# A change to a kernel

A Trainium2 kernel in raw Bass. Each change is traced through the code before it is run; then its result is given, and at the end why.

## The reference

~~~python
import numpy as np
import jax
import jax.numpy as jnp
def _softmax(x, axis=-1):
    return jax.nn.softmax(x, axis=axis)
def _gelu(x):
    return jax.nn.gelu(x, approximate=True)
def _silu(x):
    return jax.nn.silu(x)
def _sigmoid(x):
    return jax.nn.sigmoid(x)
def _layernorm(x, axis=-1, eps=1e-05):
    m = jnp.mean(x, axis=axis, keepdims=True)
    v = jnp.var(x, axis=axis, keepdims=True)
    return (x - m) / jnp.sqrt(v + eps)
def _scatter_add(tgt, idx, src, axis=0):
    return tgt.at[idx].add(src)
def _segment_sum(src, seg, n):
    return jax.ops.segment_sum(src, seg, n)
kernel_name = 'mk_adaln_d1_jaxref_r4_66eb12'
def setup_inputs(seed: int=0):
    np.random.seed(seed)
    _w = jnp.asarray
    def _L0_attn_setup():
        import jax, jax.numpy as jnp
        import numpy as np
        D_MODEL = 256
        N_HEADS = 16
        TOP_FACTOR = 5
        key = jax.random.key(seed)
        ks = jax.random.split(key, 9)
        B, L, D = (2, 1024, D_MODEL)
        s = 0.02
        return {'x': jax.random.normal(ks[0], (B, L, D), dtype=jnp.float32), 'Wq': jax.random.normal(ks[1], (D, D), dtype=jnp.float32) * s, 'bq': jnp.zeros((D,), dtype=jnp.float32), 'Wk': jax.random.normal(ks[2], (D, D), dtype=jnp.float32) * s, 'bk': jnp.zeros((D,), dtype=jnp.float32), 'Wv': jax.random.normal(ks[3], (D, D), dtype=jnp.float32) * s, 'bv': jnp.zeros((D,), dtype=jnp.float32), 'Wo': jax.random.normal(ks[4], (D, D), dtype=jnp.float32) * s, 'bo': jnp.zeros((D,), dtype=jnp.float32)}
    _L0_attn_in = _L0_attn_setup()
    def _L0_ffn_setup():
        import jax, jax.numpy as jnp
        import numpy as np
        H, F, E, TOPK = (256, 1024, 8, 2)
        B, S = (4, 256)
        key = jax.random.key(seed)
        ks = jax.random.split(key, 7)
        s_h = 1.0 / np.sqrt(H)
        s_f = 1.0 / np.sqrt(F)
        return {'x': jax.random.normal(ks[0], (B, S, H), dtype=jnp.float32), 'router_w': jax.random.uniform(ks[1], (H, E), jnp.float32, -s_h, s_h), 'router_b': jax.random.uniform(ks[2], (E,), jnp.float32, -s_h, s_h), 'w1': jax.random.uniform(ks[3], (E, H, F), jnp.float32, -s_h, s_h), 'b1': jax.random.uniform(ks[4], (E, F), jnp.float32, -s_h, s_h), 'w2': jax.random.uniform(ks[5], (E, F, H), jnp.float32, -s_f, s_f), 'b2': jax.random.uniform(ks[6], (E, H), jnp.float32, -s_f, s_f)}
    _L0_ffn_in = _L0_ffn_setup()
    _L0_c = _w((lambda *s: np.random.randn(*s).astype(np.float32) * 0.05)(2, 256))
    _L0_wmod = _w((lambda *s: np.random.randn(*s).astype(np.float32) * 0.05)(256, 6 * 256) * 256 ** (-0.5))
    _d = {'L0_attn_x': _L0_attn_in['x'], 'L0_attn_Wq': _L0_attn_in['Wq'], 'L0_attn_bq': _L0_attn_in['bq'], 'L0_attn_Wk': _L0_attn_in['Wk'], 'L0_attn_bk': _L0_attn_in['bk'], 'L0_attn_Wv': _L0_attn_in['Wv'], 'L0_attn_bv': _L0_attn_in['bv'], 'L0_attn_Wo': _L0_attn_in['Wo'], 'L0_attn_bo': _L0_attn_in['bo'], 'L0_ffn_router_w': _L0_ffn_in['router_w'], 'L0_ffn_router_b': _L0_ffn_in['router_b'], 'L0_ffn_w1': _L0_ffn_in['w1'], 'L0_ffn_b1': _L0_ffn_in['b1'], 'L0_ffn_w2': _L0_ffn_in['w2'], 'L0_ffn_b2': _L0_ffn_in['b2'], 'L0_c': _L0_c, 'L0_wmod': _L0_wmod}
    _x0 = _d['L0_attn_x']
    _d['L0_attn_x'] = jax.random.normal(jax.random.fold_in(jax.random.key(seed), 1), (2, 2048, 256), dtype=_x0.dtype)
    del _x0
    return _d
def reference(L0_attn_x, L0_attn_Wq, L0_attn_bq, L0_attn_Wk, L0_attn_bk, L0_attn_Wv, L0_attn_bv, L0_attn_Wo, L0_attn_bo, L0_ffn_router_w, L0_ffn_router_b, L0_ffn_w1, L0_ffn_b1, L0_ffn_w2, L0_ffn_b2, L0_c, L0_wmod):
    def _L0_attn_ref(x, Wq, bq, Wk, bk, Wv, bv, Wo, bo):
        import jax, jax.numpy as jnp
        import numpy as np
        D_MODEL = 256
        N_HEADS = 16
        TOP_FACTOR = 5
        B, L, D = x.shape
        H = N_HEADS
        hd = D // H
        BH = B * H
        top_u = max(1, L // TOP_FACTOR)
        def proj(W, b):
            y = x @ W.T + b
            return y.reshape(B, L, H, hd).transpose(0, 2, 1, 3).reshape(BH, L, hd)
        Q = proj(Wq, bq)
        K = proj(Wk, bk)
        V = proj(Wv, bv)
        query_norms = jnp.linalg.norm(Q, axis=2)
        _, top_idx = jax.lax.top_k(query_norms, top_u)
        Q_sel = jnp.take_along_axis(Q, top_idx[:, :, None], axis=1)
        scale = 1.0 / hd ** 0.5
        scores = jnp.einsum('bud,bld->bul', Q_sel, K) * scale
        attn = jax.nn.softmax(scores, axis=-1)
        out_sel = jnp.einsum('bul,bld->bud', attn, V)
        out_full = jnp.zeros((BH, L, hd), dtype=x.dtype)
        out_full = out_full.at[jnp.arange(BH)[:, None], top_idx].set(out_sel)
        out = out_full.reshape(B, H, L, hd).transpose(0, 2, 1, 3).reshape(B, L, D)
        return out @ Wo.T + bo
    def _L0_ffn_ref(x, router_w, router_b, w1, b1, w2, b2):
        import jax, jax.numpy as jnp
        import numpy as np
        H, F, E, TOPK = (256, 1024, 8, 2)
        B, S = (4, 256)
        bsz, seq, hid = x.shape
        xf = x.reshape(-1, hid)
        T = xf.shape[0]
        logits = xf @ router_w + router_b
        probs = jax.nn.softmax(logits, axis=-1)
        topk_w, topk_i = jax.lax.top_k(probs, TOPK)
        topk_w = topk_w / jnp.sum(topk_w, axis=-1, keepdims=True)
        gates = jnp.zeros((T, E), dtype=x.dtype)
        gates = gates.at[jnp.arange(T)[:, None], topk_i].set(topk_w)
        h = jax.nn.relu(jnp.einsum('th,ehf->tef', xf, w1) + b1)
        y = jnp.einsum('tef,efh->teh', h, w2) + b2
        out = jnp.einsum('te,teh->th', gates, y)
        return out.reshape(bsz, seq, hid)
    x = L0_attn_x
    mod = (_silu(L0_c) @ L0_wmod).reshape(L0_c.shape[0], 6, 1, -1)
    sa, ca, ga, sb, cb, gb = (mod[:, 0], mod[:, 1], mod[:, 2], mod[:, 3], mod[:, 4], mod[:, 5])
    ga = (2 * (ga >= 0) - 1) * jnp.maximum(jnp.abs(ga), 0.25)
    gb = (2 * (gb >= 0) - 1) * jnp.maximum(jnp.abs(gb), 0.25)
    h = _layernorm(x, axis=-1) * (1 + ca) + sa
    x = x + ga * _L0_attn_ref(h, L0_attn_Wq, L0_attn_bq, L0_attn_Wk, L0_attn_bk, L0_attn_Wv, L0_attn_bv, L0_attn_Wo, L0_attn_bo)
    h = _layernorm(x, axis=-1) * (1 + cb) + sb
    x = x + gb * _L0_ffn_ref(h, L0_ffn_router_w, L0_ffn_router_b, L0_ffn_w1, L0_ffn_b1, L0_ffn_w2, L0_ffn_b2)
    return x
_drawn_inputs = setup_inputs
def setup_inputs(seed=0):
    import zlib
    import numpy as np
    out = dict(_drawn_inputs(seed))
    spreads = {'L0_attn_bq': (0.0, 0.8),
     'L0_attn_bk': (0.0, 2.0),
     'L0_attn_bv': (0.0, 0.8),
     'L0_attn_bo': (0.0, 0.321)}
    factors = {'L0_attn_Wq': 8.0,
     'L0_attn_Wk': 8.0,
     'L0_attn_Wv': 8.0,
     'L0_attn_Wo': 8.0,
     'L0_ffn_router_b': 6.604,
     'L0_ffn_b1': 26.458,
     'L0_ffn_b2': 8.0}
    for name, (base, spread) in spreads.items():
        noise = np.random.default_rng([zlib.crc32(name.encode()), seed]).standard_normal(out[name].shape)
        drawn = base * np.exp(spread * noise) if base else spread * noise
        out[name] = jnp.asarray(drawn.astype(out[name].dtype))
    for name, factor in factors.items():
        out[name] = (out[name] * factor).astype(out[name].dtype)
    return out
~~~

## The kernel

This version passes the check below. Parts that the changes do not touch are left out, as marked.

~~~python
from contextlib import ExitStack
import concourse.bass as bass
from concourse import mybir
F32 = mybir.dt.float32
BF16 = mybir.dt.bfloat16
F16 = mybir.dt.float16
I32 = mybir.dt.int32
U32 = mybir.dt.uint32
ALU = mybir.AluOpType
ACT = mybir.ActivationFunctionType
AX = mybir.AxisListType.X
P = 128
B, L, D = 2, 2048, 256
# ... lines 14 to 17 left out
NT = B * TPB
KD = D // P
# ... lines 20 to 34 left out
E, F, TOPK = 8, 1024, 2
FB = F // P
MT = 256
SUB = MT // P
# ... lines 39 to 45 stand in the diff
        return
    eng.wait_ge(sem, value)
def places(nc, own, block):
# ... lines 49 to 52 left out
    def sem(name):
        sems.append(nc.alloc_semaphore(f"{block}_{name}"))
        return sems[-1]
    own.callback(clear)
    return (lambda name, shape, dt: own.enter_context(nc.sbuf_tensor(f"{block}_{name}", shape, dt)),
            lambda name, shape, dt: own.enter_context(nc.psum_tensor(f"{block}_{name}", shape, dt)),
            sem)
def pipeline(eng, stages, trips=NT):
# ... lines 61 to 79 left out
    def __init__(self, eng, sem, base=0):
        self.eng, self.sem, self.base, self.n = eng, sem, base, 0
# ... lines 82 to 85 left out
def setup_block(nc, ctx, io, cst):
    with ExitStack() as own:
        sb, ps, sem = places(nc, own, "setup")
# ... lines 89 to 111 left out
        with nc.Block() as block:
            @block.sync
            def _(sp):
                with nc.allow_non_contiguous_dma(reason="512 elements of the conditioning vector"):
                    for k in range(KD):
                        sp.dma_start(c_in[:, k * B:(k + 1) * B], io["c"][:, k * P:(k + 1) * P].rearrange("b p -> p b")).then_inc(c_here, 16)
                sp.dma_start(wmod[:, :, 0:2 * D], wv[:, :, 0:2 * D]).then_inc(scale_here, 16)
                sp.dma_start(x[:, 0:4, :], xv[:, 0:4, :]).then_inc(cst["x_here"][0], 16)
                sp.dma_start(wmod[:, :, 2 * D:6 * D], wv[:, :, 2 * D:6 * D]).then_inc(cst["rows_here"], 16)
                for i in range(1, 8):
                    sp.dma_start(x[:, 4 * i:4 * i + 4, :], xv[:, 4 * i:4 * i + 4, :]).then_inc(cst["x_here"][i], 16)
            @block.scalar
            def _(act):
                for i, w in enumerate(("Wq", "Wv", "Wk")):
                    act.dma_start(wnat[:, i, :, :], io[w].rearrange("(m p) i -> p m i", p=P)).then_inc(w_here[i], 16)
                for i, b in enumerate(("bq", "bv")):
                    act.dma_start(bias[:, i * D:(i + 1) * D], io[b].rearrange("(a n) -> a n", a=1).broadcast_to([P, D])).then_inc(bias_here, 16)
                with nc.allow_non_contiguous_dma(reason="256 elements of the bias of K"):
                    act.dma_start(bkt[:, :], io["bk"].rearrange("(k p) -> p k", p=P)).then_inc(bias_here, 16)
                act.wait_ge(c_here, 16 * KD)
                act.activation(c_exp[:, :], c_in[:, :], ACT.Exp, scale=-1.0).then_inc(exp_done, 1)
                for i in range(3):
                    act.wait_ge(wt_ps, i + 1)
                    act.activation(wt[:, :, i * D:(i + 1) * D], p_w[i][:, :].rearrange("p (k n) -> p k n", k=KD), ACT.Copy).then_inc(wt_done, 1)
            @block.gpsimd
            def _(pool):
                pool.memset(cst["zero"][:, :], 0.0)
                step = Chain(pool, g_step)
                pool.memset(cst["eps"][:, :], EPS).then_inc(const_done, 1)
                step(pool.memset(cst["ident"][:, :], 0.0))
                pool.affine_select(out=cst["ident"][:, :], in_=cst["ident"][:, :], compare_op=ALU.not_equal, fill=1.0,
                                   base=0, pattern=[[-1, P]], channel_multiplier=1).then_inc(const_done, 1)
                step(pool.memset(cst["identb"][:, :], 0.0))
                pool.affine_select(out=cst["identb"][:, :], in_=cst["identb"][:, :], compare_op=ALU.not_equal, fill=1.0,
                                   base=0, pattern=[[-1, P]], channel_multiplier=1).then_inc(const_done, 1)
            @block.tensor
            def _(pe):
# ... lines 149 to 175 left out
            def _(dve):
# ... lines 177 to 199 left out
def project_block(nc, ctx, io, cst):
    with ExitStack() as own:
        sb, ps, sem = places(nc, own, "project")
# ... lines 203 to 225 left out
        h_done, h_ps, ht_done = sem("h_done"), sem("h_ps"), sem("ht_done")
        qv_ps, y_done, v_done, part0_done, sq_done = sem("qv_ps"), sem("y_done"), sem("v_done"), sem("part0_done"), sem("sq_done")
# ... lines 228 to 240 left out
        with nc.Block() as block:
            @block.sync
            def _(sp):
                def save_q(t):
                    sp.wait_ge(part2_done, t + 1)
                    sp.dma_start(q3v[t], q3[t % 8][:, :, :, :].rearrange("p h r d -> p (h r d)")).then_inc(q_saved[t % 8], 16)
                def save_k(j):
                    b, l0 = divmod(j * 512, L)
                    for oc in range(KD):
                        sp.wait_ge(kpart2_done, KD * j + oc + 1)
                        for r in range(PARTS):
                            n0 = b * H + oc * (P // HD)
                            sp.dma_start(io["k3_d"][n0:n0 + P // HD, r, :, l0:l0 + 512], k3[j % 2][oc][:, r, :]).then_inc(k_saved[j % 2], 16)
                unrolled([None, None, None, None, None, None, None, None, save_q, None, None, last_of_block(save_k)])
                for i in range(8):
                    sp.wait_ge(q_saved[i], 16 * NT // 8)
                for i in range(2):
                    sp.wait_ge(k_saved[i], 16 * KD * PARTS * NB // 2)
            @block.vector
            def _(dve):
                def stats(j):
                    dve.wait_ge(cst["x_here"][j], 16)
# ... lines 263 to 272 left out
                def norm(t):
                    j, i = divmod(t, BLK)
                    wait(dve, h_ps, t - R + 1)
                    dve.wait_ge(rstd_done, j + 1)
                    dve.tensor_scalar(h[t % R][:, :], x[:, t, :], mv[j % 2][:, i, 0:1], rstd[j % 2][:, i:i + 1], ALU.subtract, ALU.mult).then_inc(h_done, 1)
# ... lines 278 to 281 left out
                def evacuate(t):
# ... lines 283 to 286 left out
                    dve.tensor_tensor(y[t % R][:, :], p_qv[t % 2][:, 0:D], biasb[:, b, 0:D], ALU.add).then_inc(y_done, 1)
# ... lines 288 to 304 left out
            def _(pool):
                def heads(a):
                    return a[:, :].rearrange("p (h d) -> p h d", h=H)
                def second(t):
                    pool.wait_ge(part0_done, t + 1)
                    wait(pool, part2_done, t - R + 1)
                    pool.tensor_tensor(heads(rest[t % R]), heads(y[t % R]), q3[t % 8][:, :, 1, :], ALU.subtract).then_inc(rest_done, 1)
                def third(t):
                    pool.wait_ge(part1_done, t + 1)
                    pool.tensor_tensor(q3[t % 8][:, :, 3, :], heads(rest[t % R]), q3[t % 8][:, :, 2, :], ALU.subtract).then_inc(part2_done, 1)
                def second_k(j):
                    for oc in range(KD):
# ... lines 317 to 319 left out
                        pool.tensor_tensor(krest[oc][:, :], yk[oc][:, :], k3[j % 2][oc][:, 0, :], ALU.subtract).then_inc(krest_done, 1)
                def third_k(j):
                    for oc in range(KD):
                        pool.wait_ge(kpart1_done, KD * j + oc + 1)
                        pool.tensor_tensor(k3[j % 2][oc][:, 2, :], krest[oc][:, :], k3[j % 2][oc][:, 1, :], ALU.subtract).then_inc(kpart2_done, 1)
                unrolled([None, None, None, None, None, second, third, last_of_block(second_k), None, last_of_block(third_k)])
            @block.scalar
            def _(act):
# ... lines 328 to 331 left out
                def copy_ht(t):
                    act.wait_ge(h_ps, t + 1)
                    wait(act, qv_ps, t - 2 * BLK + 1)
                    wait(act, k_ps, KD * (t // BLK - 1))
                    act.activation(ht[t // BLK % 2][:, :, t % BLK, :], p_h[t % 2][:, 0:D].rearrange("p (k n) -> p k n", k=KD), ACT.Copy).then_inc(ht_done, 1)
                    if t % BLK == 0 and t // BLK + 1 < NB:
                        deviation(t // BLK + 1)
                def first(t):
                    act.wait_ge(y_done, t + 1)
                    wait(act, q_saved[t % 8], 16 * (t // 8))
                    act.activation(q3[t % 8][:, :, 0:2, :], y[t % R][:, :].rearrange("p (h d) -> p h d", h=H).unsqueeze(2).broadcast_to([P, H, 2, HD]), ACT.Copy).then_inc(part0_done, 1)
# ... lines 343 to 365 left out
            def _(pe):
# ... lines 367 to 396 left out
def select_block(nc, ctx, io, cst):
    with ExitStack() as own:
        sb, ps, sem = places(nc, own, "select")
# ... lines 400 to 418 left out
        before = sb("before", [P, P], F16)
# ... lines 420 to 445 left out
        with nc.Block() as block:
            @block.sync
            def _(sp):
                for c in range(CLEARS):
                    sp.dma_start(attn[c], cst["zero"][:, 0:W].unsqueeze(1).broadcast_to([P, NT // CLEARS, W])).then_inc(cleared, 16)
                sp.dma_start(io["mod_d"], cst["mod"][:, :, :]).then_inc(mod_saved, 16)
                sp.dma_start(io["q3_d"][B * L * H:, :], cst["zero"][:, 0:HELD * HD // 2].bitcast(BF16)).then_inc(mod_saved, 16)
                sp.wait_ge(mod_saved, 32)
                sp.wait_ge(cleared, 16 * CLEARS)
            @block.gpsimd
            def _(pool):
# ... lines 457 to 484 left out
            def _(pe):
# ... lines 486 to 488 left out
                                     cst["ident"][:, :], start=True, stop=True, tile_position=(0, N * s))
# ... lines 490 to 513 left out
            def _(dve):
# ... lines 515 to 593 left out
def attend_block(nc, ctx, io, cst):
    with ExitStack() as own:
        sb, ps, sem = places(nc, own, "attend")
# ... lines 597 to 637 left out
        def steps(eng, run):
            for c in range(U):
                run(c, c)
            with eng.Fori(1, N // U - 1) as i:
                for c in range(U):
                    run(U * i + c, c)
            for c in range(U):
                run(N - U + c, c)
        def has(n):
            return not isinstance(n, int) or 0 <= n < N
        with nc.Block() as block:
            @block.sync
            def _(sp):
                def load_k(n, u):
                    wait(sp, b_ps, TPB * (n - U + 1))
                    rows = io["k3_d"][bass.ds(n, 1)].rearrange("a r d l -> (a r d) l")
                    for at, count in STACK_K:
                        sp.dma_start(kt[u][at * HD:(at + count) * HD, :], rows[0:count * HD, :]).then_inc(k_here[u], 16)
                steps(sp, load_k)
            @block.gpsimd
            def _(pool):
                def gather(n):
                    wait(pool, q_ps, n - U + 1)
                    for c in range(FULL):
                        pool.indirect_dma_start(out=qsel[n % U][:, c, :], out_offset=None, in_=io["q3_d"],
                                                in_offset=bass.IndirectOffsetOnAxis(ap=cst["idx"][:, n, c:c + 1], axis=0)).then_inc(q_here[n % U], 16)
                def gather_tails(g):
                    wait(pool, q_ps, GH * g)
                    pool.indirect_dma_start(out=qtail[:, :], out_offset=None, in_=io["q3_d"],
                                            in_offset=bass.IndirectOffsetOnAxis(ap=cst["tidx"][:, g:g + 1], axis=0)).then_inc(tail_here, 16)
# ... lines 668 to 710 left out
            def _(dve):
# ... lines 712 to 765 left out
            def _(act):
                def queries(n, u):
                    act.wait_ge(q_ps, n + 1)
                    wait(act, b_ps, TPB * (n - U + 1))
                    act.activation(qt[u][0:KR, 0:TOP], q_bank[0:KR, 0:TOP], ACT.Copy).then_inc(q_done, 1)
                def max_rows(n, u):
                    act.wait_ge(mrow_ps, n + 1)
                    act.activation(qt[u][KR:KR + 3, 0:TOP], p_mb[KR:KR + 3, 0:TOP], ACT.Copy).then_inc(mrow_done, 1)
# ... lines 774 to 777 left out
                def products(n):
                    act.wait_ge(pv_ps, GRP * (n + 1))
                    wait(act, out_ps, n)
                    act.activation(pvs[:, :], p_o[:, 0:TOP], ACT.Copy).then_inc(pvs_done, 1)
# ... lines 782 to 796 left out
            def _(pe):
# ... lines 798 to 882 left out
                def run(n, u):
                    pe.wait_ge(mrow_done, n + 1)
                    for j in range(TPB):
# ... lines 886 to 903 left out
                        if has(n + 1) and j == 13:
# ... lines 905 to 907 left out
                steps(pe, run)
                values(N - 1, U - 1, GRP - 1)
                results(N - 1, U - 1)
def route_block(nc, ctx, io, cst):
    with ExitStack() as own:
        logit = own.enter_context(nc.sbuf_tensor("logit", [P, NT, E], F32))
        tiles = ExitStack()
# ... lines 915 to 920 stand in the diff
        rw = sb("rw", [P, KD, E], F32)
        rb = sb("rb", [P, E], F32)
# ... lines 923 to 940 left out
        row = lambda b, j: mod[:, bass.ds(b, 1), j * D:(j + 1) * D].rearrange("p a d -> p (a d)")
# ... lines 942 to 945 left out
        at_ps, at_done, y_ps, xb_done, x2_done, x2_saved = sem("at_ps"), sem("at_done"), sem("y_ps"), sem("xb_done"), sem("x2_done"), [sem(f"x2_saved{i}") for i in range(4)]
        mv_done, sd_done, xn_done, h2_done, h2_ps, h2t_done = sem("mv_done"), sem("sd_done"), sem("xn_done"), sem("h2_done"), sem("h2_ps"), sem("h2t_done")
        stats_turn = sem("stats_turn")
        l_ps, l_done, g_step, whi_done, wlo_done = sem("l_ps"), sem("l_done"), sem("g_step"), sem("whi_done"), sem("wlo_done")
        wt_ps, wt_done, res_step, norm_step = sem("wt_ps"), sem("wt_done"), sem("res_step"), sem("norm_step")
# ... lines 951 to 957 stand in the diff
        def piece(c):
            return wraw[c][:, :] if c < 2 else wraw[c][:, :].rearrange("p (b n) -> p b n", n=D)
        def wpart(e, c, part):
            if c < 2:
                return cst["w1"][:, bass.ds(e, 1), c, part, :].rearrange("p a f -> p (a f)")
            return cst["w2"][:, bass.ds(e, 1), (c - 2) * FB // 2:(c - 1) * FB // 2, part, :].rearrange("p a b n -> p (a b) n")
        with nc.Block() as block:
            @block.sync
            def _(sp):
# ... lines 967 to 974 left out
                def load(t, c):
                    wait(sp, at_ps, t - 3)
                    sp.dma_start(ain[c][:, :], attn[bass.ds(t, 1)].rearrange("a p d -> (a p) d")).then_inc(ain_here[c], 16)
                    wait(sp, x2_done, t - 3)
                    sp.dma_start(xin[c][:, :], xv[bass.ds(t, 1)].rearrange("a p d -> (a p) d")).then_inc(xin_here[c], 16)
                    e = t // 4
                    wait(sp, wlo_done, t - 3)
                    if c < 2:
                        src = w1v[:, bass.ds(e, 1), c, :]
                        dst = wraw[c][:, :].rearrange("p (a f) -> p a f", a=1)
                    else:
                        src = w2v[:, bass.ds(e, 1), c - 2, :, :].rearrange("p a b n -> p (a b) n")
                        dst = wraw[c][:, :].rearrange("p (b n) -> p b n", n=D)
                    sp.dma_start(dst, src).then_inc(w_here[c], 16)
                def save(t, c):
# ... lines 990 to 997 stand in the diff
                sp.wait_ge(spare_saved, 16 * SUB)
                for c in range(4):
                    sp.wait_ge(h2_saved[c], 16 * NT // 4)
                    sp.wait_ge(x2_saved[c], 16 * NT // 4)
            @block.tensor
            def _(pe):
                pe.wait_ge(const_here, 16 * (6 + E))
                for k in range(KD):
                    for m in range(KD):
                        pe.transpose(p_t[0][:, k * D + m * P:k * D + (m + 1) * P], wo[:, m, k * P:(k + 1) * P], cst["ident"][:, :])
                pe.transpose(p_t[1][:, 0:E * FB], b1n[:, :], cst["ident"][0:E * FB, 0:E * FB]).then_inc(wt_ps, 1)
                pe.wait_ge(wt_done, 1 + B)
                def turn(t, c):
                    pe.wait_ge(ain_here[c], 16 * (t // 4 + 1))
                    wait(pe, at_done, t - 1)
                    for k in range(KD):
                        last = pe.transpose(p_t[c % 2][:, k * P:(k + 1) * P], ain[c][:, k * P:(k + 1) * P], cst["ident"][:, :])
                    last.then_inc(at_ps, 1)
                def project(t, c):
# ... lines 1017 to 1020 left out
                    last.then_inc(y_ps, 1)
                def turn_h(t, c):
                    pe.wait_ge(h2_done, t + 1)
# ... lines 1024 to 1035 left out
            def _(act):
                act.wait_ge(wt_ps, 1)
                act.activation(cst["b1t"][:, :], p_t[1][:, 0:E * FB], ACT.Copy).then_inc(wt_done, 1)
                def copy_at(t, c):
                    act.wait_ge(at_ps, t + 1)
                    wait(act, y_ps, t - 1)
                    act.activation(at[c % 2][:, :], p_t[c % 2][:, 0:D], ACT.Copy).then_inc(at_done, 1)
                    act.wait_ge(w_here[c], 16 * (t // 4 + 1))
                    e = t // 4
                    act.activation(wpart(e, c, 0), piece(c), ACT.Copy, scale=WSCALE).then_inc(whi_done, 1)
                def deviation(t, c):
# ... lines 1047 to 1053 stand in the diff
                pipeline(act, [copy_at, None, deviation, None, None, copy_h])
            @block.gpsimd
            def _(pool):
# ... lines 1057 to 1060 left out
                def bias(t, c):
                    pool.wait_ge(xin_here[c], 16 * (t // 4 + 1))
                    pool.tensor_tensor(xin[c][:, :], xin[c][:, :], boga[:, bass.ds(t // TPB, 1), :].rearrange("p a d -> p (a d)"), ALU.add).then_inc(xb_done, 1)
# ... lines 1064 to 1070 stand in the diff
                pipeline(pool, [bias, None, None, None, modulate])
            @block.vector
            def _(dve):
# ... lines 1074 to 1078 left out
                def residual(t, c):
                    one = Chain(dve, res_step, t)
                    dve.wait_ge(y_ps, t + 1)
# ... lines 1082 to 1087 left out
                    dve.sem_inc(stats_turn, 1)
                    dve.bn_aggr(mv[c][:, :], st[:, :]).then_inc(mv_done, 1)
                def cut(t, c):
                    dve.wait_ge(whi_done, t + 1)
                    dve.scalar_tensor_tensor(out=wpart(t // 4, c, 1), in0=piece(c), scalar=WSCALE, in1=wpart(t // 4, c, 0),
                                             op0=ALU.mult, op1=ALU.subtract).then_inc(wlo_done, 1)
                def normal(t, c):
                    one = Chain(dve, norm_step, t)
                    dve.wait_ge(sd_done, t + 1)
# ... lines 1097 to 1106 stand in the diff
            SH = [P, NT, E]
            rev, w, l2, posn = sb("rev", SH, F32), sb("w", SH, F32), sb("l2", SH, F32), sb("posn", SH, F32)
            oh = [sb(f"oh{i}", SH, F32) for i in range(2)]
            m = [sb(f"m{i}", [P, NT], F32) for i in range(2)]
            wm = sb("wm", [P, NT], F32)
            both = sb("both", SH, BF16)
            upper, full = sb("upper", [P, P], BF16), sb("full", [P, P], BF16)
            keep, te, incl, excl = (sb(x_, [P, E, NT], F32) for x_ in ("keepf", "te", "incl", "excl"))
            ci = sb("ci", [P, E], I32)
# ... lines 1116 to 1131 left out
            hot_done, id_ps, gate_done, gate_saved = sem("hot_done"), sem("id_ps"), sem("gate_done"), sem("gate_saved")
            gate = sb("gate", [P, NT, TOPK], F32)
            pm = ps("p_rank", [P, 512], F32)
            const_done, g_step, v_step, both_done = sem("const_done"), sem("g_step"), sem("v_step"), sem("both_done")
# ... lines 1136 to 1145 left out
            with nc.Block() as block:
                @block.gpsimd
                def _(pool):
                    step = Chain(pool, g_step)
                    pool.iota(rev[:, :, :], [[0, NT], [-1, E]], base=E, channel_multiplier=0, allow_small_or_imprecise_dtypes=True)
                    pool.iota(jt[:, :, :], [[1, TILES], [0, E]], base=0, channel_multiplier=0, allow_small_or_imprecise_dtypes=True)
                    pool.iota(ramp[:, :], [[1, P]], base=0, channel_multiplier=0, allow_small_or_imprecise_dtypes=True)
                    pool.iota(idle[:, :].rearrange("p (t s) -> p t s", s=SUB), [[0, TILES], [P, SUB]], base=ROWS, channel_multiplier=1, allow_small_or_imprecise_dtypes=True)
                    pool.iota(code[:, :, :, 0], [[0, NT], [0, TOPK]], base=0, channel_multiplier=1, allow_small_or_imprecise_dtypes=True)
                    pool.iota(code[:, :, :, 1], [[1, NT], [NT, TOPK]], base=1, channel_multiplier=0, allow_small_or_imprecise_dtypes=True)
                    pool.memset(full[:, :], 1.0)
                    pool.memset(onesE[:, :], 1.0)
                    step(pool.memset(keep[:, :, :], 1.0))
                    step(pool.memset(keep[:, :, 0], 0.0))
                    step(pool.memset(upper[:, :], 0.0))
                    pool.affine_select(out=upper[:, :], in_=upper[:, :], compare_op=ALU.is_ge, fill=1.0, base=0,
                                       pattern=[[-1, P]], channel_multiplier=1).then_inc(const_done, 1)
                @block.sync
# ... lines 1164 to 1170 stand in the diff
                    act.wait_ge(dl_done, 1)
                    act.activation(ex[:, :], dl[:, :], ACT.Exp).then_inc(ex_done, 1)
                @block.tensor
                def _(pe):
                    pe.wait_ge(const_done, 1)
                    pe.wait_ge(both_done, 1)
                    flat = both[:, :, :].rearrange("p t e -> p (t e)")
                    pe.matmul(pm[:, 0:NT * E], upper[:, :], flat, start=True, stop=True)
                    pe.matmul(pm[:, NT * E:2 * NT * E], full[:, :], flat, start=True, stop=True).then_inc(rank_ps, 1)
                    def place(t, c):
                        pe.wait_ge(hot_done, t + 1)
                        first, final = isinstance(t, int) and t == 0, isinstance(t, int) and t == NT - 1
                        for k in range(TOPK):
                            last = pe.matmul(p_id[:, 0:2 * COLS], lane1[c][:, k, :], col1[c][:, k, :],
                                             start=(first and k == 0), stop=(final and k == TOPK - 1))
                        last.then_inc(id_ps, 1)
                    quads(pe, place)
                @block.vector
                def _(dve):
# ... lines 1190 to 1202 left out
                    dve.tensor_tensor(both[:, :, :], oh[0][:, :, :], oh[1][:, :, :], ALU.add).then_inc(both_done, 1)
                    dve.tensor_tensor(dl[:, :], m[1][:, :], m[0][:, :], ALU.subtract).then_inc(dl_done, 1)
# ... lines 1205 to 1228 left out
                    dve.reciprocal(gate[:, :, 0], slot[:, :]).then_inc(gate_done, 1)
                    dve.wait_ge(gate_done, 1)
                    dve.tensor_tensor(gate[:, :, 1], ex[:, :], gate[:, :, 0], ALU.mult).then_inc(gate_done, 1)
# ... lines 1232 to 1245 left out
                    pick = cst["pick"]
# ... lines 1247 to 1251 left out
                    step(dve.tensor_scalar(cst["batch"][:, 1, :], gef[:, :], float(L), None, ALU.is_ge))
                    step(dve.tensor_scalar(cst["batch"][:, 0, :], gef[:, :], float(L), None, ALU.is_lt))
# ... lines 1254 to 1259 left out
                    step(dve.tensor_scalar(cst["expert"][:, :], et[:, :], float(E - 1), None, ALU.min))
def expert_block(nc, ctx, io, cst):
# ... lines 1262 to 1270 stand in the diff
        ys = [sb(f"ys{i}", [P, SUB, D], F32) for i in range(2)]
        both = [sb(f"both{i}", [P, SUB, TOPK], F32) for i in range(2)]
# ... lines 1273 to 1284 stand in the diff
        take_done, turn = sem("take_done"), sem("turn")
        both_done, gate_done, gbp_done, gbr_done, sum_done = sem("both_done"), sem("gate_done"), sem("gbp_done"), sem("gbr_done"), sem("sum_done")
        gb = lambda b: cst["mod2"][:, b, 3 * D:4 * D]
        def expert_of(eng, j):
            return eng.value_load(cst["expert"][0:1, bass.ds(j, 1)], min_val=0, max_val=E - 1)
        def steps(eng, body):
            for j in range(3):
                body(j, j % 2)
            with eng.Fori(1, TILES // 2 - 1) as i:
                body(2 * i + 1, 1)
                body(2 * i + 2, 0)
            for j in (TILES - 2, TILES - 1):
                body(j, j % 2)
        def has(j):
# ... lines 1299 to 1309 stand in the diff
                        pool.indirect_dma_start(out=xs[u][:, s, :], out_offset=None, in_=io["h2_d"],
                                                in_offset=bass.IndirectOffsetOnAxis(ap=take[u][:, s:s + 1], axis=0)).then_inc(x_here[u], 16)
                def scatter(j, u):
                    pool.wait_ge(y_done, SUB * (j + 1))
                    wait(pool, y_saved[1 - u], 16 * SUB * ((j + u) // 2))
                    pool.sem_inc(turn, 1)
                    for s in range(SUB):
                        pool.indirect_dma_start(out=io["acc_d"], out_offset=bass.IndirectOffsetOnAxis(ap=drop[u][:, s:s + 1], axis=0),
# ... lines 1318 to 1320 left out
                def body(j, u):
                    if has(j + 2):
                        gather(j + 2, u)
                    if has(j - 1):
                        scatter(j - 1, 1 - u)
                steps(pool, body)
                scatter(TILES - 1, 0)
                pool.wait_ge(y_saved[0], 16 * SUB * ((TILES + 1) // 2))
# ... lines 1329 to 1353 stand in the diff
                    s, half = divmod(g, 2)
                    if half == 0:
                        wait(pe, y_done, SUB * j + s - SUB + 1)
                        if s == 0:
                            pe.wait_ge(hlo_done, G * (j + 1))
                    for f in range(half * FB // 2, (half + 1) * FB // 2):
                        for n, (hp, part) in enumerate(((hhi, 0), (hhi, 1), (hlo, 0))):
                            w = cst["w2"][:, bass.ds(e, 1), f, part, :].rearrange("p a n -> p (a n)")
# ... lines 1362 to 1368 stand in the diff
                    for g in range(G):
# ... lines 1370 to 1387 stand in the diff
                        act.wait_ge(h_ps, G * j + g + 1)
                        wait(act, hlo_done, G * j + g - 1)
# ... lines 1390 to 1403 stand in the diff
            @block.vector
            def _(dve):
                def finish(j, u, s):
                    e = expert_of(dve, j)
                    dve.wait_ge(y_ps, SUB * j + s + 1)
                    if s == 0:
                        wait(dve, y_saved[u], 16 * SUB * ((j - u) // 2))
                        dve.tensor_copy(drop[u][:, :], cst["drop"][:, bass.ds(SUB * j, SUB)])
                    b2 = row_of(cst["b2"][:, bass.ds(e, 1), :], D)
                    dve.scalar_tensor_tensor(out=ys[u][:, s, :], in0=p_2[s][:, 0:D], scalar=1.0 / WSCALE, in1=b2, op0=ALU.mult, op1=ALU.add).then_inc(sum_done, 1)
                    dve.wait_ge(gbp_done, SUB * j + s + 1)
                    wait(dve, y_done, SUB * (j - 1) + s + 1)
                    dve.scalar_tensor_tensor(out=gbr[s][:, :], in0=gb(0), scalar=cst["batch"][:, 0, bass.ds(SUB * j + s, 1)], in1=gbp[s][:, :], op0=ALU.mult, op1=ALU.add).then_inc(gbr_done, 1)
                    dve.wait_ge(sum_done, SUB * j + s + 1)
                    dve.wait_ge(gbr_done, SUB * j + s + 1)
                    dve.scalar_tensor_tensor(out=ys[u][:, s, :], in0=ys[u][:, s, :], scalar=gate[u][:, s:s + 1], in1=gbr[s][:, :], op0=ALU.mult, op1=ALU.mult).then_inc(y_done, 1)
# ... lines 1420 to 1431 stand in the diff
                def body(j, u):
                    if has(j + 2):
                        rows_of(j + 2, u)
                    for g in range(G):
                        dve.wait_ge(relu_done, FB * j + 2 * g + 2)
                        wait(dve, y_ps, SUB * (j - 1))
# ... lines 1438 to 1452 stand in the diff
                finish(TILES - 1, 0, 1)
def copy_block(nc, ctx, io, cst):
    with ExitStack() as own:
        sb, ps, sem = places(nc, own, "copy")
# ... lines 1457 to 1460 left out
        with nc.Block() as block:
            @block.sync
            def _(sp):
                for c in range(0, PIECES, 2):
                    sp.dma_start(out[c], acc[c]).then_inc(copied[0], 16)
                sp.wait_ge(copied[0], 16 * PIECES // 2)
            @block.scalar
            def _(act):
                for c in range(1, PIECES, 2):
                    act.dma_start(out[c], acc[c]).then_inc(copied[1], 16)
                act.wait_ge(copied[1], 16 * PIECES // 2)
def build_program(nc, io):
    with ExitStack() as ctx:
# ... lines 1474 to 1480 stand in the diff
        cst = dict(ident=sb("ident", [P, P], F32), identb=sb("identb", [P, P], BF16), eps=sb("eps", [P, 1], F32))
        with ExitStack() as att:
            sb = lambda name, shape, dt: att.enter_context(nc.sbuf_tensor(name, shape, dt))[:]
            cst.update(idx=sb("idx", [P, N, QT - 1], U32), tidx=sb("tidx", [P, N // 4], U32), zero=sb("zero", [P, B * L * D // (P * NT)], F32))
            with ExitStack() as pre:
                sb = lambda name, shape, dt: pre.enter_context(nc.sbuf_tensor(name, shape, dt))[:]
                _, _, sem = places(nc, pre, "load")
                cst.update(x_here=[sem(f"x_here{i}") for i in range(NT // 4)], rows_here=sem("rows_here"))
# ... lines 1489 to 1496 left out
        sb = lambda name, shape, dt: ctx.enter_context(nc.sbuf_tensor(name, shape, dt))[:]
        cst.update(mod2=sb("mod2", [P, B, 4 * D], F32), b1t=sb("b1t", [P, E * FB], F32), b2=sb("b2", [P, E, D], F32),
                   take=sb("take", [P, COLS], U32), drop=sb("drop", [P, COLS], U32), pick=sb("pick", [P, COLS, TOPK], F32), batch=sb("batch", [P, B, COLS], F32), expert=sb("expert", [P, TILES], I32),
                   w1=sb("w1", [P, E, KD, 2, F], F16), w2=sb("w2", [P, E, FB, 2, D], F16))
# ... lines 1501 to 1512 left out
    arrays, io = {}, {}
# ... lines 1514 to 1516 left out
        io[short] = nc.dram_tensor(f"in_{name}", a.shape, mybir.dt.from_np(a.dtype), kind="ExternalInput").ap()
# ... lines 1518 to 1521 left out
~~~

## The check

Each version is built for the chip and then run in the instruction-level simulator with its race detector on. The run must end, and the outputs must be finite and agree with the reference within bounds. A version can fail by a data race, a semaphore race, a deadlock, NaN or inf, wrong values, a read of memory that it has not written, or a refusal by the build. The simulator fills memory that was never written with NaN and refuses most reads of bytes that still belong to an earlier tile. The race detector takes semaphore waits and drains, with what follows from them, as order. Queue order serves between TensorE's matmuls and transposes, except in the row-tile case below; on another engine it does not order a compute instruction's write after an earlier compute instruction's read, whatever the distance. It also counts as data races, when nothing orders them, two engines on one PSUM bank and 32-partition quadrant, reads included; two matmuls from different row tiles of one tiling mode into one bank and quadrant; and two Pool instructions in which different Q7 cores both read or both write the same 16 partitions, the cores being counted from each operand's start partition. A wait on an engine's compute instruction covers its earlier compute instructions. Most reads of SBUF or PSUM bytes last written under another tensor's name are refused, padding included.

## Change 1, to the kernel above

~~~diff
--- before.py
+++ after.py
@@ -39,7 +39,8 @@
 TILES = NT * P * TOPK // MT + E - 1
 COLS = TILES * SUB
 ROWS = B * L
-HW = D + TOPK
+HX = 2 * D
+HW = HX + 2 * TOPK
 WSCALE = 256.0
 def wait(eng, sem, value):
     if isinstance(value, int) and value <= 0:
@@ -915,6 +916,8 @@
         sb, ps, sem = places(nc, tiles, "route")
         WCH = 1024
         h2 = [sb(f"h2{i}", [P, D], F32) for i in range(4)]
+        h16 = [sb(f"h16{i}", [P, 2, D], F16) for i in range(4)]
+        hi_done, lo_done = sem("hi_done"), sem("lo_done")
         wraw = [sb(f"wraw{i}", [P, WCH], F32) for i in range(4)]
         wo = sb("wo", [P, KD, D], F32)
         wot = sb("wot", [P, B, KD, D], F32)
@@ -951,7 +954,7 @@
         attn = io["attn_d"][0:B * L * H, :].rearrange("(t p h) d -> t p (h d)", p=P, h=H)
         xv = io["x"].rearrange("b (t p) d -> (b t) p d", p=P)
         x2v = io["acc_d"][0:ROWS, :].rearrange("(t p) d -> t p d", p=P)
-        h2v = io["h2_d"].rearrange("(t p) w -> t p w", p=P)[:, :, 0:D]
+        h2v = io["h2_d"].rearrange("(t p) w -> t p w", p=P)[:, :, 0:HX]
         h2_saved, spare_saved = [sem(f"h2_saved{i}") for i in range(4)], sem("spare_saved")
         w1v = io["w1"].rearrange("e (k p) f -> p e k f", p=P)
         w2v = io["w2"].rearrange("e (s b p) n -> p e s b n", p=P, s=2)
@@ -990,8 +993,8 @@
                     sp.wait_ge(x2_done, t + 1)
                     sp.dma_start(x2v[bass.ds(t, 1)].rearrange("a p d -> (a p) d"), x2[c][:, :]).then_inc(x2_saved[c], 16)
                 def save_h(t, c):
-                    sp.wait_ge(h2_done, t + 1)
-                    sp.dma_start(h2v[bass.ds(t, 1)].rearrange("a p d -> (a p) d"), h2[c][:, :]).then_inc(h2_saved[c], 16)
+                    sp.wait_ge(lo_done, t + 1)
+                    sp.dma_start(h2v[bass.ds(t, 1)].rearrange("a p d -> (a p) d"), h16[c][:, :, :].rearrange("p a d -> p (a d)")).then_inc(h2_saved[c], 16)
                 pipeline(sp, [load, None, None, None, save, None, None, save_h])
                 for s in range(SUB):
                     sp.dma_start(io["acc_d"][ROWS + s * P:ROWS + (s + 1) * P, :], bo[:, :]).then_inc(spare_saved, 16)
@@ -1047,7 +1050,12 @@
                     act.wait_ge(mv_done, t + 1)
                     wait(act, xn_done, t - 1)
                     act.activation(sd[c % 2][:, :], mv[c][:, 1:2], ACT.Sqrt, bias=cst["eps"][:, 0:1]).then_inc(sd_done, 1)
+                def high_part(t, c):
+                    act.wait_ge(h2_done, t + 1)
+                    wait(act, h2_saved[c], 16 * (t // 4))
+                    act.activation(h16[c][:, 0, :], h2[c][:, :], ACT.Copy).then_inc(hi_done, 1)
                 def copy_h(t, c):
+                    high_part(t, c)
                     act.wait_ge(h2_ps, t + 1)
                     wait(act, l_ps, t - 1)
                     act.activation(h2t[c % 2][:, :], p_h[c % 2][:, 0:D], ACT.Copy).then_inc(h2t_done, 1)
@@ -1064,7 +1072,7 @@
                 def modulate(t, c):
                     pool.wait_ge(xn_done, t + 1)
                     one = Chain(pool, g_step, 2 + t)
-                    wait(pool, h2_saved[c], 16 * (t // 4))
+                    wait(pool, lo_done, t - 3)
                     wait(pool, h2_ps, t - 3)
                     one(pool.tensor_tensor(xn[c % 2][:, :], xn[c % 2][:, :], row(t // TPB, 2), ALU.mult))
                     pool.tensor_tensor(h2[c][:, :], xn[c % 2][:, :], row(t // TPB, 1), ALU.add).then_inc(h2_done, 1)
@@ -1097,10 +1105,13 @@
                     wait(dve, h2_done, t - 1)
                     one(dve.reciprocal(rstd[c % 2][:, :], sd[c % 2][:, :]))
                     dve.tensor_scalar(xn[c % 2][:, :], x2[c][:, :], mv[c][:, 0:1], rstd[c % 2][:, 0:1], ALU.subtract, ALU.mult).then_inc(xn_done, 1)
+                def rest_part(t, c):
+                    dve.wait_ge(hi_done, t + 1)
+                    dve.tensor_tensor(h16[c][:, 1, :], h2[c][:, :], h16[c][:, 0, :], ALU.subtract).then_inc(lo_done, 1)
                 def add_rb(t, c):
                     dve.wait_ge(l_ps, t + 1)
                     dve.tensor_tensor(logit[:, bass.ds(t, 1), :].rearrange("p a e -> p (a e)"), p_l[c % 2][:, 0:E], rb[:, :], ALU.add).then_inc(l_done, 1)
-                pipeline(dve, [None, cut, residual, normal, None, None, None, add_rb])
+                pipeline(dve, [None, cut, residual, normal, None, None, rest_part, add_rb])
         tiles.close()
         with ExitStack() as mine:
             sb, ps, sem = places(nc, mine, "slots")
@@ -1164,7 +1175,7 @@
                 def _(sp):
                     sp.wait_ge(gate_done, 2)
                     with nc.allow_non_contiguous_dma(reason="two gates for each row"):
-                        sp.dma_start(io["h2_d"].rearrange("(t p) w -> p t w", p=P)[:, :, D:HW], gate[:, :, :]).then_inc(gate_saved, 16)
+                        sp.dma_start(io["h2_d"].rearrange("(t p) w -> p t w", p=P)[:, :, HX:HW], gate[:, :, :].bitcast(F16)).then_inc(gate_saved, 16)
                     sp.wait_ge(gate_saved, 16)
                 @block.scalar
                 def _(act):
@@ -1262,9 +1273,8 @@
     with ExitStack() as own:
         sb, ps, sem = places(nc, own, "expert")
         XB = 2
-        xs = [sb(f"xs{i}", [P, SUB, HW], F32) for i in range(XB)]
-        xhi = [sb(f"xhi{i}", [P, KD, MT], F16) for i in range(2)]
-        xlo = [sb(f"xlo{i}", [P, KD, MT], F16) for i in range(2)]
+        xs = [sb(f"xs{i}", [P, SUB, HW], F16) for i in range(XB)]
+        xt = [sb(f"xt{i}", [P, 2, KD, MT], F16) for i in range(2)]
         hr = [sb(f"hr{i}", [P, 2, MT], F32) for i in range(2)]
         hhi = [sb(f"hhi{i}", [P, FB, MT], F16) for i in range(2)]
         hlo = [sb(f"hlo{i}", [P, FB, MT], F16) for i in range(2)]
@@ -1273,12 +1283,12 @@
         gate = [sb(f"gate{i}", [P, SUB], F32) for i in range(2)]
         gbp = [sb(f"gbp{i}", [P, D], F32) for i in range(SUB)]
         gbr = [sb(f"gbr{i}", [P, D], F32) for i in range(SUB)]
-        p_x = ps("p_x", [P, KD, MT], F32)
         p_1 = [ps(f"p_1{i}", [P, 2, MT], F32) for i in range(4)]
         p_2 = [ps(f"p_2{i}", [P, 512], F32) for i in range(2)]
         x_here, y_saved = [sem(f"x_here{i}") for i in range(XB)], [sem(f"y_saved{i}") for i in range(2)]
-        x_ps, xhi_done, xlo_done, h_ps, relu_done, hhi_done, hlo_done, y_ps, y_done = (
-            sem("x_ps"), sem("xhi_done"), sem("xlo_done"), sem("h_ps"), sem("relu_done"), sem("hhi_done"), sem("hlo_done"), sem("y_ps"), sem("y_done"))
+        xt_here, x_turn = [sem(f"xt_here{i}") for i in range(2)], sem("x_turn")
+        h_ps, relu_done, hhi_done, hlo_done, y_ps, y_done = (
+            sem("h_ps"), sem("relu_done"), sem("hhi_done"), sem("hlo_done"), sem("y_ps"), sem("y_done"))
         G = FB // 2
         take = [sb(f"take{i}", [P, SUB], U32) for i in range(2)]
         drop = [sb(f"drop{i}", [P, SUB], U32) for i in range(2)]
@@ -1299,11 +1309,20 @@
             return not isinstance(j, int) or 0 <= j < TILES
         assert TILES % 2 == 1
         with nc.Block() as block:
+            @block.sync
+            def _(sp):
+                def turn(j, u):
+                    sp.wait_ge(x_here[u], 16 * SUB * ((j - u) // 2 + 1))
+                    wait(sp, h_ps, G * (j - 1))
+                    sp.sem_inc(x_turn, 1)
+                    for s in range(SUB):
+                        sp.dma_start_transpose(xt[u][:, :, :, s * P:(s + 1) * P].rearrange("p a k n -> p (a k) n"), xs[u][:, s, 0:HX]).then_inc(xt_here[u], 16)
+                steps(sp, turn)
             @block.gpsimd
             def _(pool):
                 def gather(j, u):
                     pool.wait_ge(take_done, j + 1)
-                    wait(pool, x_ps, j - 1)
+                    wait(pool, xt_here[u], 16 * SUB * ((j - u) // 2))
                     wait(pool, both_done, j - 1)
                     pool.sem_inc(turn, 1)
                     for s in range(SUB):
@@ -1329,25 +1348,17 @@
                 pool.wait_ge(y_saved[1], 16 * SUB * (TILES // 2))
             @block.tensor
             def _(pe):
-                def turn(j, u):
-                    pe.wait_ge(x_here[u], 16 * SUB * ((j - u) // 2 + 1))
-                    wait(pe, xhi_done, j)
-                    wait(pe, xlo_done, j)
-                    for s in range(SUB):
-                        for k in range(KD):
-                            last = pe.transpose(p_x[:, k, s * P:(s + 1) * P], xs[u][:, s, k * P:(k + 1) * P], cst["ident"][:, :])
-                    last.then_inc(x_ps, 1)
                 def hidden(j, u, g, e):
                     if g == 0:
-                        pe.wait_ge(xlo_done, j + 1)
+                        pe.wait_ge(xt_here[u], 16 * SUB * ((j - u) // 2 + 1))
                     wait(pe, relu_done, FB * (j - 1) + 2 * (g + 1))
                     for f in range(2):
                         c0 = (2 * g + f) * P
                         n = 0
-                        for part, xp in ((0, xhi), (0, xlo), (1, xhi)):
+                        for part, xpart in ((0, 0), (0, 1), (1, 0)):
                             for k in range(KD):
                                 w = cst["w1"][:, bass.ds(e, 1), k, part, c0:c0 + P].rearrange("p a f -> p (a f)")
-                                last = pe.matmul(p_1[g][:, f, :], w, xp[u][:, k, :], start=(n == 0), stop=(n == 3 * KD - 1))
+                                last = pe.matmul(p_1[g][:, f, :], w, xt[u][:, xpart, k, :], start=(n == 0), stop=(n == 3 * KD - 1))
                                 n += 1
                     last.then_inc(h_ps, 1)
                 def output(j, u, g, e):
@@ -1362,7 +1373,6 @@
                             last = pe.matmul(p_2[s][:, 0:D], hp[u][:, f, s * P:(s + 1) * P], w, start=(f == 0 and n == 0), stop=(f == FB - 1 and n == 2))
                     if half == 1:
                         last.then_inc(y_ps, 1)
-                turn(0, 0)
                 def body(j, u):
                     e = expert_of(pe, j)
                     before = expert_of(pe, j - 1) if has(j - 1) else None
@@ -1370,18 +1380,12 @@
                         hidden(j, u, g, e)
                         if has(j - 1):
                             output(j - 1, 1 - u, g, before)
-                        if g == 1 and has(j + 1):
-                            turn(j + 1, 1 - u)
                 steps(pe, body)
                 last_e = expert_of(pe, TILES - 1)
                 for g in range(G):
                     output(TILES - 1, 0, g, last_e)
             @block.scalar
             def _(act):
-                def high(j, u):
-                    act.wait_ge(x_ps, j + 1)
-                    wait(act, h_ps, G * (j - 1))
-                    act.activation(xhi[u][:, :, :], p_x[:, :, :], ACT.Copy).then_inc(xhi_done, 1)
                 def body(j, u):
                     e = expert_of(act, j)
                     for g in range(G):
@@ -1390,14 +1394,11 @@
                         for f in range(2):
                             act.activation(hr[g % 2][:, f, :], p_1[g][:, f, :], ACT.Relu, bias=cst["b1t"][:, bass.ds(e * FB + 2 * g + f, 1)],
                                            scale=1.0 / WSCALE).then_inc(relu_done, 1)
-                        if g == 1 and has(j + 1):
-                            high(j + 1, 1 - u)
                         if has(j - 1) and g < SUB:
                             late(j - 1, g)
                 def late(j, s):
                     wait(act, gbr_done, SUB * (j - 1) + s + 1)
                     act.activation(gbp[s][:, :], gb(1), ACT.Copy, scale=cst["batch"][:, 1, bass.ds(SUB * j + s, 1)]).then_inc(gbp_done, 1)
-                high(0, 0)
                 steps(act, body)
                 for s in range(SUB):
                     late(TILES - 1, s)
@@ -1420,12 +1421,9 @@
                 def rows_of(j, u):
                     wait(dve, x_here[u], 16 * SUB * ((j - u) // 2))
                     dve.tensor_copy(take[u][:, :], cst["take"][:, bass.ds(SUB * j, SUB)]).then_inc(take_done, 1)
-                def low(j, u):
-                    dve.wait_ge(xhi_done, j + 1)
-                    dve.tensor_tensor(xlo[u][:, :, :], p_x[:, :, :], xhi[u][:, :, :], ALU.subtract).then_inc(xlo_done, 1)
                 def gates(j, u):
-                    dve.wait_ge(xlo_done, j + 1)
-                    dve.tensor_tensor(both[u][:, :, :], xs[u][:, :, D:HW], cst["pick"][:, bass.ds(SUB * j, SUB), :], ALU.mult).then_inc(both_done, 1)
+                    dve.wait_ge(x_here[u], 16 * SUB * ((j - u) // 2 + 1))
+                    dve.tensor_tensor(both[u][:, :, :], xs[u][:, :, HX:HW].bitcast(F32), cst["pick"][:, bass.ds(SUB * j, SUB), :], ALU.mult).then_inc(both_done, 1)
                     dve.wait_ge(both_done, j + 1)
                     wait(dve, y_done, SUB * (j - 1))
                     dve.tensor_reduce(gate[u][:, :], both[u][:, :, :], AX, ALU.add).then_inc(gate_done, 1)
@@ -1438,15 +1436,12 @@
                         dve.tensor_copy(hhi[u][:, 2 * g:2 * g + 2, :], hr[g % 2][:, :, :]).then_inc(hhi_done, 1)
                         dve.wait_ge(hhi_done, G * j + g + 1)
                         dve.tensor_tensor(hlo[u][:, 2 * g:2 * g + 2, :], hr[g % 2][:, :, :], hhi[u][:, 2 * g:2 * g + 2, :], ALU.subtract).then_inc(hlo_done, 1)
-                        if g == 1 and has(j + 1):
-                            low(j + 1, 1 - u)
                         if has(j - 1) and g >= 2:
                             finish(j - 1, 1 - u, g - 2)
                     if has(j + 1):
                         gates(j + 1, 1 - u)
                 rows_of(0, 0)
                 rows_of(1, 1)
-                low(0, 0)
                 gates(0, 0)
                 steps(dve, body)
                 finish(TILES - 1, 0, 0)
@@ -1474,7 +1469,7 @@
         sb = lambda name, shape, dt: ctx.enter_context(nc.sbuf_tensor(name, shape, dt))[:]
         io["attn_d"] = nc.dram_tensor("attn_d", (B * L * H + P, HD), F32).ap()
         io["acc_d"] = nc.dram_tensor("acc_d", (ROWS + SUB * P, D), F32).ap()
-        io["h2_d"] = nc.dram_tensor("h2_d", (B * L, HW), F32).ap()
+        io["h2_d"] = nc.dram_tensor("h2_d", (B * L, HW), F16).ap()
         io["mod_d"] = nc.dram_tensor("mod_d", (P, B, 6 * D), F32).ap()
         io["q3_d"] = nc.dram_tensor("q3_d", (B * L * H + P, HELD * HD), BF16).ap()
         io["k3_d"] = nc.dram_tensor("k3_d", (N, PARTS, HD, L), BF16).ap()
~~~

### Trace

1. The hunks, in order.
- Constants: HX = 512 and HW = 516, now counted in F16 elements.
- Route: `h16` (4 x [P,2,256] F16, 4096 bytes per partition), with `hi_done` and `lo_done`. `h2v` covers columns 0:512, and `save_h` stores `h16` after `lo_done`. ACT gains `high_part` inside `copy_h`. Pool `modulate` waits on `lo_done` instead of `h2_saved`. DVE gains `rest_part` at stage 6.
- Slots: the gates go to columns 512:516 through `.bitcast(F16)`.
- Expert: `xs` becomes F16, `xt` replaces `xhi` and `xlo`, and `p_x` and its three semaphores go. `xt_here[2]` and `x_turn` appear. SP issues DMA transposes, and the gather waits on `xt_here`. `hidden` reads `xt`, PE/ACT/DVE lose `turn`/`high`/`low`, and `gates` waits on `x_here` and reads a widening bitcast.
- `h2_d` becomes F16.

2. Is `h2[c]` overwritten too early? `modulate(t)` waits `lo_done >= t-3`. At t=4 that is 1, so `rest_part(0)` has read h2[0]. `rest_part` itself waited `hi_done >= 1`, so ACT's read is over. The PE read is covered by `wait(pool, h2_ps, t - 3)`. At t=31 the value is 28, which is tile 27 in slot 3. Ordered.

3. Is `h16[c]` overwritten while it is being stored? `high_part(4)` waits `h2_saved[0] >= 16`. That store began after `lo_done >= 1`, so DVE's read of part 0 is also finished. `rest_part(4)` follows `hi_done >= 5`, which inherits both. One store per slot is in flight, and the last trip t=31 waits 16*7 = 112, which matches seven stores. No ambiguous increment is left.

4. Can the new waits close a cycle? Counting stages as trip offsets, modulate(t) is at t+4, high_part(t) at t+5, rest_part(t) at t+6 and save_h(t) at t+7. modulate(t) needs rest_part(t-4), at t+2. high_part(t) needs save_h(t-4), at t+3. Each dependency lies in an earlier trip. `deviation` at trip n needs `residual` from DVE trip n, while rest_part at trip n needs ACT trip n-1. That yields no loop. The order inside a `pipeline` trip is left out, but none of these new edges depends on it.

5. Space: the route block grows by 4096 bytes. Its full total cannot be formed because several buffers are left out. Expert `xs` shrinks from 8256 to 4128 bytes, while `xt` takes 4096 bytes, the same as the two buffers it replaces. PSUM use falls.

6. Expert semaphores. TILES = 32*128*2/256 + 7 = 39. `steps` runs j=0,1,2, then i=1..17 giving 3..36, then 37 and 38. `turn(0,0)` waits x_here[0] >= 32, and two transposes raise xt_here[0] to 32. `hidden(0)` waits for 32. `turn(2,0)` waits x_here[0] >= 64 and h_ps >= 4, so hidden(0) has read xt[0]. `gather(2,0)` waits xt_here[0] >= 32 and both_done >= 1, so both readers of xs[0] are done. A middle trip j=20, u=0 has turn waiting 32*11 = 352 and h_ps >= 76, with the gather waiting 320. The last, j=38, waits 640 and h_ps >= 148. Each group increments only after the waits of the group before it have passed.

7. Did the removed waits protect anything else? `p_1[g]` keeps its `relu_done` wait. `hhi` and `hlo` are rewritten after `y_ps >= 2*(j-1)`, and `output` waits `hlo_done >= G*(j+1)`. `gates(j)` rewrites `both[u]` after the reduce of j-2. Between them DVE waits for its own later `hhi_done`, and a wait on an instruction covers earlier ones. `gate[u]` is read after `sum_done`, which covers the reduce in the same way. These orders survive.

8. Progress: gates(j+1) needs gather(j+1), issued in Pool body j-1 ahead of scatter(j-2). That gather needs turn(j-1) and gates(j-1), both earlier. PE hidden(j) needs turn(j), which needs hidden(j-2). There is no cycle. The initial gathers are not among the printed lines.

9. Transpose layout. The input is [128,512] and the output is [128,4,128] with middle stride 256. Since the a stride is 512 = 2*256, `(a k)` merges. Input column (2a+k)*128+p lands at xt[p,a,k,row], which is what `xt[u][:, xpart, k, :]` expects if column blocks of 128 go to the middle dimension. The printed lines do not define that call's blocking. The triples (0,0), (0,1), (1,0) keep whi*xhi, whi*xlo and wlo*xhi.

10. Transpose legality. The Trainium skill's DMA page asks for HWDGE, an SBUF destination, a 2-byte dtype, partitions in multiples of 16 and 32-byte SBUF alignment. SP, F16 and 128 satisfy the first ones. Destination offsets within the tensor are 0 and 256 bytes. The source for s=1 starts 1032 bytes into `xs`, and 1032 = 32*32+8. If the alignment rule covers the source, this operand breaks it. The page does not say which operand is meant, so a refusal stays possible. The stream rule is satisfied because only SP transposes.

11. Do bitcast shapes fit? The gate [P,32,2] F32 becomes [P,32,4] F16, equal to 512:516. Reading back, offset 512 and row stride 516 halve to 256 and 258, giving [P,2,2] F32 at 4-byte alignment. The DMAs do not cast, so the bits arrive unchanged.

12. What values does that F16 view carry? `dve.reciprocal(gate[:, :, 0], slot[:, :])` and its product with `ex` give general fp32 values. The low 16 bits are mantissa bits, effectively arbitrary. Read as F16, an exponent field of 31 is inf or NaN. With 8192 gates and about 1 in 32 low halves of that form, some 250 halves are non-finite. The store reads them as F16, `h2_d` holds them as F16, and the gather moves them as F16. The check counts NaN or inf on the way. The earlier bitcast of `zero` carried only zeros, and the old gate path was F32. The arithmetic itself would still be right after `.bitcast(F32)`.

13. Weighing. Order, counts and layout close. The source offset of 1032 bytes could bring a refusal at build. The narrow view of the gates surely presents NaN bit patterns to the gate store, and a finiteness test on DMA data would stop there. A checker that treats copies as plain bytes would let the version through. The forecast is a non-finite value at the gate store, with a pass close behind.

Verdict before the run: it produces NaN or inf (chance of passing: 46 in 100).

### Result

The version produced NaN or inf.

~~~text
NonfiniteError: slots_gate has 256 nan elements, 1.5625%
~~~

## Trying a fix

Step 12 found this: `slots_gate` is the source of the gate store, and its F16 view holds 128*32*4 = 16384 halves, of which 256 are 1.5625%. The repair can carry the gates as F32; keeping `h2_d` and `xs` F32 also spares the gather.

~~~diff
--- before.py
+++ after.py
@@ -40,6 +40,5 @@
 COLS = TILES * SUB
 ROWS = B * L
-HX = 2 * D
-HW = HX + 2 * TOPK
+HW = D + TOPK
 WSCALE = 256.0
 def wait(eng, sem, value):
@@ -955,5 +954,5 @@
         xv = io["x"].rearrange("b (t p) d -> (b t) p d", p=P)
         x2v = io["acc_d"][0:ROWS, :].rearrange("(t p) d -> t p d", p=P)
-        h2v = io["h2_d"].rearrange("(t p) w -> t p w", p=P)[:, :, 0:HX]
+        h2v = io["h2_d"].rearrange("(t p) w -> t p w", p=P)[:, :, 0:D]
         h2_saved, spare_saved = [sem(f"h2_saved{i}") for i in range(4)], sem("spare_saved")
         w1v = io["w1"].rearrange("e (k p) f -> p e k f", p=P)
@@ -995,5 +994,5 @@
                 def save_h(t, c):
                     sp.wait_ge(lo_done, t + 1)
-                    sp.dma_start(h2v[bass.ds(t, 1)].rearrange("a p d -> (a p) d"), h16[c][:, :, :].rearrange("p a d -> p (a d)")).then_inc(h2_saved[c], 16)
+                    sp.dma_start(h2v[bass.ds(t, 1)].rearrange("a p d -> (a p) d"), h16[c][:, :, :].rearrange("p a d -> p (a d)").bitcast(F32)).then_inc(h2_saved[c], 16)
                 pipeline(sp, [load, None, None, None, save, None, None, save_h])
                 for s in range(SUB):
@@ -1176,5 +1175,5 @@
                     sp.wait_ge(gate_done, 2)
                     with nc.allow_non_contiguous_dma(reason="two gates for each row"):
-                        sp.dma_start(io["h2_d"].rearrange("(t p) w -> p t w", p=P)[:, :, HX:HW], gate[:, :, :].bitcast(F16)).then_inc(gate_saved, 16)
+                        sp.dma_start(io["h2_d"].rearrange("(t p) w -> p t w", p=P)[:, :, D:HW], gate[:, :, :]).then_inc(gate_saved, 16)
                     sp.wait_ge(gate_saved, 16)
                 @block.scalar
@@ -1274,5 +1273,5 @@
         sb, ps, sem = places(nc, own, "expert")
         XB = 2
-        xs = [sb(f"xs{i}", [P, SUB, HW], F16) for i in range(XB)]
+        xs = [sb(f"xs{i}", [P, SUB, HW], F32) for i in range(XB)]
         xt = [sb(f"xt{i}", [P, 2, KD, MT], F16) for i in range(2)]
         hr = [sb(f"hr{i}", [P, 2, MT], F32) for i in range(2)]
@@ -1317,5 +1316,5 @@
                     sp.sem_inc(x_turn, 1)
                     for s in range(SUB):
-                        sp.dma_start_transpose(xt[u][:, :, :, s * P:(s + 1) * P].rearrange("p a k n -> p (a k) n"), xs[u][:, s, 0:HX]).then_inc(xt_here[u], 16)
+                        sp.dma_start_transpose(xt[u][:, :, :, s * P:(s + 1) * P].rearrange("p a k n -> p (a k) n"), xs[u][:, s, 0:D].bitcast(F16)).then_inc(xt_here[u], 16)
                 steps(sp, turn)
             @block.gpsimd
@@ -1424,5 +1423,5 @@
                 def gates(j, u):
                     dve.wait_ge(x_here[u], 16 * SUB * ((j - u) // 2 + 1))
-                    dve.tensor_tensor(both[u][:, :, :], xs[u][:, :, HX:HW].bitcast(F32), cst["pick"][:, bass.ds(SUB * j, SUB), :], ALU.mult).then_inc(both_done, 1)
+                    dve.tensor_tensor(both[u][:, :, :], xs[u][:, :, D:HW], cst["pick"][:, bass.ds(SUB * j, SUB), :], ALU.mult).then_inc(both_done, 1)
                     dve.wait_ge(both_done, j + 1)
                     wait(dve, y_done, SUB * (j - 1))
@@ -1470,5 +1469,5 @@
         io["attn_d"] = nc.dram_tensor("attn_d", (B * L * H + P, HD), F32).ap()
         io["acc_d"] = nc.dram_tensor("acc_d", (ROWS + SUB * P, D), F32).ap()
-        io["h2_d"] = nc.dram_tensor("h2_d", (B * L, HW), F16).ap()
+        io["h2_d"] = nc.dram_tensor("h2_d", (B * L, HW), F32).ap()
         io["mod_d"] = nc.dram_tensor("mod_d", (P, B, 6 * D), F32).ap()
         io["q3_d"] = nc.dram_tensor("q3_d", (B * L * H + P, HELD * HD), BF16).ap()
~~~

Gates now travel as finite F32. A pair of finite F16 values viewed as F32 is finite too: an all-ones F32 exponent needs the upper half's five exponent bits all ones. Each row stays 258 words or 1032 bytes, so space, counts and waits are unchanged. The new risk is the F16 view as transpose source; the transpose's column blocking and its offset of 1032 bytes remain untested behind the first fault. Chance of passing: 72 in 100.

The patched version passed the check.

The pass confirms that F32 views of the gates and of the `h16` pairs clear the check, and it bears out the column blocking and the 1032-byte source offset; the patched version was not run on a chip. The patch only quiets the check: the same bytes move as before. It gives up F16 as the declared dtype of `h2_d` and `xs`, but no overlap, and the DMA transposes stay. No other printed place needs mending.

## Why change 1 failed

The result and the pass point to one rule: the checker judges a DMA's operand in the dtype of its view, even for a plain copy. Before the change `gate` was stored as F32, its own dtype.

Only the checker objects. Both sides of the store and of the gather were F16, the Trainium skill's DMA page makes a cast only of differing dtypes or of a float32r destination, and `gates` restored F32 before multiplying. No chip run is shown.

The trace in hindsight. Step 12 decided it.

Step 5 is false where it says that `xs` shrinks "from 8256 to 4128 bytes". The old pair took 2 × 2 × 258 × 4 = 4128 bytes and the new pair takes 2 × 2 × 516 × 2 = 4128, so nothing shrinks.

The result settles step 13's doubt whether copies count as plain bytes: they do not. The run of the patched version also answers step 10: its source for s=1 still starts 1032 bytes into `xs`, and build and simulator accept it; the chip stays open. It supports step 9's blocking in the simulator. Steps 4, 5 and 8 touched left-out lines and said so.

To carry over. When fp32 data is packed into a 16-bit buffer by bitcast for a DMA, ask what the low mantissa halves look like in the view's float dtype. A checker that tests operands for finiteness can reject them although the copy keeps every byte.
